# A change to a kernel

A Trainium2 kernel in Tile for eight cores. Each change is traced through the code before it is run; then its result is given, and at the end why.

## The inputs

From the reference program:

~~~python
kernel_name = 'mk_decoder_preln_d1_seqx_r4_7b2e3e'
~~~

The reference program's inputs, by name, type and shape, before any split over the cores:

~~~text
x: bfloat16 [4, 512, 512]
ctx_512: bfloat16 [4, 1601, 128]
L0_attn_wq: bfloat16 [512, 512]
L0_attn_bq: bfloat16 [512]
L0_attn_wk: bfloat16 [512, 512]
L0_attn_bk: bfloat16 [512]
L0_attn_wv: bfloat16 [512, 512]
L0_attn_bv: bfloat16 [512]
L0_attn_wo: bfloat16 [512, 512]
L0_attn_bo: bfloat16 [512]
L0_xattn_Wq: bfloat16 [512, 512]
L0_xattn_Wkv_expand: bfloat16 [1024, 128]
L0_xattn_Wout: bfloat16 [512, 512]
L0_ffn_proj1: bfloat16 [2048, 512]
L0_ffn_proj1_bias: bfloat16 [2048]
L0_ffn_proj2: bfloat16 [512, 2048]
L0_ffn_proj2_bias: bfloat16 [512]
L0_ffn_gate_w: bfloat16 [512, 8]
~~~

## The kernel

This version passes the check below.

~~~python
from contextlib import ExitStack
import concourse.bass as bass
from concourse import mybir
from concourse.libnrt import PhysicalAddress
from concourse.replica_groups import get_dma_mask_from_physical, logical_to_physical_core_id
BF = mybir.dt.bfloat16
F32 = mybir.dt.float32
I32 = mybir.dt.int32
AF = mybir.ActivationFunctionType
ALU = mybir.AluOpType
AX = mybir.AxisListType
ET = mybir.EngineType
P = 128
H = 16
SCALE = 1.0 / (32.0 ** 0.5)
EPS = 1e-5
RZ_LO, RZ_HI = 1e-28, 1e28
NEG = -3e38
def input_shard_spec():
    return {
        "x": (("core_a", "core_b"), None, None),
        "ctx_512": (("core_a", "core_b"), None, None),
    }
def kernel(tc, ins, outs):
    nc = tc.nc
    out = outs[0]
    x, ctx = ins["x"], ins["ctx_512"]
    with ExitStack() as es:
        wp = es.enter_context(tc.tile_pool(name="w", bufs=1))
        sb = es.enter_context(tc.tile_pool(name="sb", bufs=2))
        attn_scope = es.enter_context(ExitStack())
        ap = attn_scope.enter_context(tc.tile_pool(name="ap", bufs=1))
        early_scope = es.enter_context(ExitStack())
        wa = early_scope.enter_context(tc.tile_pool(name="wa", bufs=1))
        ps_s = es.enter_context(tc.tile_pool(name="ps_s", bufs=3, space=bass.MemoryType.PSUM))
        ps_p = es.enter_context(tc.tile_pool(name="ps_p", bufs=2, space=bass.MemoryType.PSUM))
        def pp(shape=(P, 512), dt=F32):
            return ps_p.tile(list(shape), dt, name="pp")
        def ss(shape=(P, 2, 512), dt=F32):
            return ps_s.tile(list(shape), dt, name="ss")
        xv = x[0].rearrange("(t i p) d -> i t p d", p=2, t=2)
        xin = [wa.tile([P, 2, 512], BF, name=f"xin{t}") for t in range(2)]
        for t in (1, 0):
            nc.sync.dma_start(out=xin[t][:, 0, :], in_=xv[:, t, 0])
            nc.scalar.dma_start(out=xin[t][:, 1, :], in_=xv[:, t, 1])
        def wT(pool, name, src, rows, cols):
            t = pool.tile([P, cols // P, rows], BF, name=name)
            nc.sync.dma_start_transpose(out=t[:], in_=src)
            return t
        def colbias16(name, src, n):
            b16 = wp.tile([P, n // P], BF, name=name)
            with nc.allow_non_contiguous_dma(reason="small bias"):
                nc.sync.dma_start(out=b16[:], in_=src.rearrange("(m p) -> p m", p=P))
            return b16
        def rowbias(name, src):
            b16 = wp.tile([P, 512], BF, name=name)
            nc.sync.dma_start(out=b16[:], in_=src.unsqueeze(0).to_broadcast([P, 512]))
            return b16
        wkT = wT(wa, "wkT", ins["L0_attn_wk"][:, :], 512, 512)
        bq = colbias16("bq", ins["L0_attn_bq"][:], 512)
        wqT = wT(wa, "wqT", ins["L0_attn_wq"][:, :], 512, 512)
        bv = rowbias("bv", ins["L0_attn_bv"][:])
        wvT = wT(wa, "wvT", ins["L0_attn_wv"][:, :], 512, 512)
        ctxT = wT(wp, "ctxT", ctx[0, 0:512, :], 512, 128)
        wkvT = wT(wp, "wkvT", ins["L0_xattn_Wkv_expand"][:, :], 1024, 128)
        bo = rowbias("bo", ins["L0_attn_bo"][:])
        woT = wT(wp, "woT", ins["L0_attn_wo"][:, :], 512, 512)
        w2qT = wT(wp, "w2qT", ins["L0_xattn_Wq"][:, :], 512, 512)
        w2oT = wT(wp, "w2oT", ins["L0_xattn_Wout"][:, :], 512, 512)
        p1b16 = colbias16("p1b16", ins["L0_ffn_proj1_bias"][:], 2048)
        p2b = rowbias("p2b", ins["L0_ffn_proj2_bias"][:])
        bk = colbias16("bk", ins["L0_attn_bk"][:], 512)
        p1T = wT(wp, "p1T", ins["L0_ffn_proj1"][:, :], 2048, 512)
        p2T = wT(wp, "p2T", ins["L0_ffn_proj2"][:, :], 512, 2048)
        par_v = nc.vector.snap(nc.vector.partition_id() % 2)
        par_g = nc.gpsimd.snap(nc.gpsimd.partition_id() % 2)
        onesf = wp.tile([P, P], F32, name="onesf")
        nc.vector.memset(onesf[:], 1.0)
        mhalf = wp.tile([P, 1], F32, name="mhalf")
        nc.vector.memset(mhalf[:], -0.5)
        warm = wp.tile([P, 1], F32, name="warm")
        nc.scalar.activation(warm[:], onesf[:, 0:1], AF.Exp)
        ident = wp.tile([P, P], BF, name="ident")
        nc.gpsimd.affine_select(out=ident[:], in_=onesf[:], pattern=[[-1, P]], base=0, channel_multiplier=1,
                                compare_op=ALU.is_equal, fill=0.0)
        vaug = wp.tile([P, 4, H, 33], BF, name="vaug")
        v2aug = wp.tile([P, 4, H, 33], BF, name="v2aug")
        nc.vector.memset(vaug[:, :, :, 32:33], 1.0)
        nc.vector.memset(v2aug[:, :, :, 32:33], 1.0)
        onesb = wp.tile([P, 1], BF, name="onesb")
        nc.vector.memset(onesb[:], 1.0)
        zero = wp.tile([P, 512], BF, name="zero")
        nc.gpsimd.memset(zero[:], 0.0)
        junk = pp()
        masks = wp.tile([P, 2, 64], BF, name="masks")
        rzs = wp.tile([P, 64], F32, name="rzs")
        for p_ in range(2):
            nc.gpsimd.affine_select(out=masks[:, p_, :], in_=onesf[:, 0:64], pattern=[[2, 64]], base=p_,
                                    channel_multiplier=-1, compare_op=ALU.is_ge, fill=0.0)
        m2 = wp.tile([P, 2, 64], BF, name="m2")
        for a in range(2):
            nc.gpsimd.tensor_copy(m2[:, a, :], masks[:, bass.ds(par_g, 1), :].rearrange("p o f -> p (o f)"))
        def ln_stats(src, tag, bufs=2):
            st = sb.tile([P, 6], F32, name="st" + tag, bufs=bufs)
            nc.vector.bn_stats(out=st[:], in_=src)
            mv = sb.tile([P, 2], F32, name="mv" + tag, bufs=bufs)
            nc.vector.bn_aggr(out=mv[:], in_=st[:])
            ve = sb.tile([P, 1], F32, name="ve" + tag, bufs=bufs)
            nc.vector.tensor_scalar(ve[:], mv[:, 1:2], EPS, None, op0=ALU.add)
            rs = sb.tile([P, 1], F32, name="rs" + tag, bufs=bufs)
            nc.gpsimd.tensor_tensor(rs[:], ve[:], mhalf[:], op=ALU.pow)
            return mv, rs
        def keep_warm(ps, n):
            for _ in range(n):
                nc.tensor.matmul(ps, zero[:, 0:P], zero[:], start=True, stop=True, skip_group_check=True)
        def ln_first(srcs_):
            mk = lambda shape, dt, nm: [sb.tile(shape, dt, name=nm, bufs=4) for _ in range(4)]
            st, mv = mk([P, 6], F32, "sta"), mk([P, 2], F32, "mva")
            ve, rs, nb = mk([P, 1], F32, "vea"), mk([P, 1], F32, "rsa"), mk([P, 1], F32, "nba")
            h = mk([P, 512], BF, "ha")
            def aggr(ii):
                for i in ii:
                    nc.vector.bn_aggr(out=mv[i][:], in_=st[i][:])
                for i in ii:
                    nc.vector.tensor_scalar(ve[i][:], mv[i][:, 1:2], EPS, None, op0=ALU.add)
                    nc.gpsimd.tensor_tensor(rs[i][:], ve[i][:], mhalf[:], op=ALU.pow)
            def scale_act(i):
                nc.vector.tensor_scalar(nb[i][:], mv[i][:, 0:1], rs[i][:], -1.0, op0=ALU.mult, op1=ALU.mult)
                nc.scalar.activation(h[i][:], srcs_[i], AF.Identity, bias=nb[i][:], scale=rs[i][:])
            nc.vector.bn_stats(out=st[0][:], in_=srcs_[0])
            nc.vector.bn_stats(out=st[1][:], in_=srcs_[1])
            aggr((0, 1))
            nc.vector.bn_stats(out=st[2][:], in_=srcs_[2])
            scale_act(0)
            nc.vector.bn_stats(out=st[3][:], in_=srcs_[3])
            scale_act(1)
            aggr((2, 3))
            for i in (2, 3):
                nc.vector.tensor_scalar(h[i][:], srcs_[i], mv[i][:, 0:1], rs[i][:], op0=ALU.subtract, op1=ALU.mult)
            return h
        def ln_apply(src, stats, tag, bufs=2):
            mv, rs = stats
            h = sb.tile([P, 512], BF, name="h" + tag, bufs=bufs)
            for a in range(2):
                nc.vector.tensor_scalar(h[:, 256 * a:256 * a + 256], src[:, 256 * a:256 * a + 256], mv[:, 0:1], rs[:],
                                        op0=ALU.subtract, op1=ALU.mult)
            return h
        def h_transpose(h, dstT, evac):
            pt = pp((P, 4, P), BF)
            for k in range(4):
                nc.tensor.transpose(pt[:, k, :], h[:, k * P:(k + 1) * P], ident[:])
            if evac is None:
                return lambda: nc.vector.tensor_copy(dstT, pt[:])
            if evac == "act":
                nc.scalar.copy(dstT, pt[:])
            else:
                nc.vector.tensor_copy(dstT, pt[:])
        def ln(src, tag):
            return ln_apply(src, ln_stats(src, tag), tag)
        hAB = [wa.tile([P, 2, 4, P], BF, name=f"hAB{t}") for t in range(2)]
        hown = [wa.tile([P, 4, P], BF, name=f"hown{t}") for t in range(2)]
        kT = wp.tile([P, 4, 512], BF, name="kT")
        k2T = wp.tile([P, 4, 512], BF, name="k2T")
        qT = [wp.tile([P, 4, P], BF, name=f"qT{t}") for t in range(2)]
        q2T = [wp.tile([P, 4, P], BF, name=f"q2T{t}") for t in range(2)]
        xown = [wp.tile([P, 512], BF, name=f"xown{t}") for t in range(2)]
        x2 = [wp.tile([P, 512], F32, name=f"x2_{t}") for t in range(2)]
        x3b = [wp.tile([P, 512], F32, name=f"x3b{t}") for t in range(2)]
        gT = [wp.tile([P, 16, P], BF, name=f"gT{t}") for t in range(2)]
        p1b = wp.tile([P, 16], F32, name="p1b")
        pieces = [(1, 0, 512), (0, 0, 256), (0, 256, 256)]
        mine = [wp.tile([P, n], BF, name=f"mine{i}") for i, (t, c0, n) in enumerate(pieces)]
        every = [wp.tile([P, 8, n], BF, name=f"every{i}") for i, (t, c0, n) in enumerate(pieces)]
        def hj(j):
            return hAB[j // 2][:, j % 2]
        def bcol(b):
            return b[:].unsqueeze(2).to_broadcast([P, 4, P])
        def proj_T(w, rhs, dst, bias, evac="dve", big=False, warm=0):
            ps = ss((P, 4, P)) if big else pp((P, 4, P))
            keep_warm(ps[:].rearrange("p a b -> p (a b)"), warm)
            for m in range(4):
                for k in range(4):
                    nc.tensor.matmul(ps[:, m, :], w[:, k, m * P:(m + 1) * P], rhs[:, k, :], start=k == 0, stop=k == 3)
            if bias is not None:
                nc.vector.tensor_tensor(dst, ps[:], bcol(bias), op=ALU.add)
            elif evac == "act":
                nc.scalar.copy(dst, ps[:])
            else:
                nc.vector.tensor_copy(dst, ps[:])
        def proj_k_half(ps, g, t):
            for k in range(4):
                nc.tensor.matmul(ps[:, 2 * t:2 * t + 2, :], wkT[:, k, g * P:(g + 1) * P], hAB[t][:, :, k, :],
                                 start=k == 0, stop=k == 3, skip_group_check=True)
        def proj_k_out(ps, g):
            nc.vector.tensor_copy(kT[:, g, :], ps[:].rearrange("p j q -> p (j q)"))
        def proj_k(g):
            ps = pp((P, 4, P))
            proj_k_half(ps, g, 1)
            proj_k_half(ps, g, 0)
            proj_k_out(ps, g)
        def proj_q(t, g):
            ps = pp((P, P))
            for k in range(4):
                nc.tensor.matmul(ps[:], wqT[:, k, g * P:(g + 1) * P], hown[t][:, k, :], start=k == 0, stop=k == 3)
            nc.vector.tensor_scalar(qT[t][:, g, :], ps[:], bqf[:, g:g + 1], None, op0=ALU.add)
        def proj_q0(a):
            ps = pp((P, 2, P))
            for i in range(2):
                g = 2 * a + i
                for k in range(4):
                    nc.tensor.matmul(ps[:, i, :], wqT[:, k, g * P:(g + 1) * P], hown[0][:, k, :], start=k == 0, stop=k == 3)
            return lambda: nc.vector.tensor_tensor(qT[0][:, 2 * a:2 * a + 2, :], ps[:],
                                                   bqf[:, 2 * a:2 * a + 2].unsqueeze(2).to_broadcast([P, 2, P]), op=ALU.add)
        def proj_v(j):
            ps = pp()
            for k in range(4):
                nc.tensor.matmul(ps[:], hj(j)[:, k, :], wvT[:, k, :], start=k == 0, stop=k == 3)
            return lambda: nc.vector.tensor_tensor(vaug[:, j, :, 0:32], ps[:].rearrange("p (h d) -> p h d", d=32),
                                                   bv[:].rearrange("p (h d) -> p h d", d=32), op=ALU.add)
        def k2_pair(a):
            ps = ss()
            for i in range(2):
                m = 2 * a + i
                nc.tensor.matmul(ps[:, i, :], wkvT[:, 0, m * P:(m + 1) * P], ctxT[:, 0, :], start=True, stop=True)
            nc.scalar.copy(k2T[:, 2 * a:2 * a + 2, :], ps[:])
        def v2_pair(a):
            ps = ss()
            for i in range(2):
                t = 2 * a + i
                nc.tensor.matmul(ps[:, i, :], ctxT[:, 0, t * P:(t + 1) * P], wkvT[:, 0, 512:1024], start=True, stop=True)
            src = ps[:].rearrange("p t (h d) -> p t h d", d=32)
            dst = v2aug[:, 2 * a:2 * a + 2, :, 0:32]
            for i in range(2):
                nc.scalar.copy(dst[:, i], src[:, i])
        SELF = [(j, 0, j * P, P) for j in range(4)]
        CROSS = [[(1, 64, 0, 64), (0, 0, 64, P)],
                 [(3, 64, 0, 64), (2, 0, 64, P), (0, 0, 192, P), (1, 0, 320, P)]]
        PVORD = [[1, 0], [3, 2, 0, 1]]
        def scores(g, qT_, kT_, blocks, dst, off):
            tiles = [ss(), ss()]
            width = blocks[-1][2] + blocks[-1][3]
            for (j, q0, c0, w) in blocks:
                for h in range(4):
                    nc.tensor.matmul(tiles[h // 2][:, h % 2, c0:c0 + w], kT_[32 * h:32 * h + 32, g, j * P:(j + 1) * P],
                                     qT_[32 * h:32 * h + 32, g, q0:q0 + w], start=True, stop=True, skip_group_check=True)
            for a in range(2):
                nc.scalar.activation(dst[:, 2 * a:2 * a + 2, off:off + width], tiles[a][:, :, 0:width], AF.Exp, scale=SCALE)
        def s_self(t, g):
            pT = ap.tile([P, 4, 512], BF, name="pT", bufs=7)
            scores(g, qT[t], kT, SELF, pT, 0)
            return pT
        def s_cross(t, g):
            dst = pT2[t][g]
            scores(g, q2T[t], k2T, CROSS[t], dst, 64)
            return dst
        def mask(t, *gs):
            for g in gs:
                dst = pT2[t][g]
                mb = m2[:].rearrange("p a f -> p (a f)").unsqueeze(1).to_broadcast([P, 4, P])
                nc.vector.tensor_tensor(dst[:, :, 64:192], dst[:, :, 64:192], mb, op=ALU.mult)
        def pv(t, gs, pTs_, v_, order, ob, zc, warm=0):
            bank = pp()
            keep_warm(bank[:], warm)
            m = len(gs)
            ps = bank[:, 0:132 * m].rearrange("p (h d) -> p h d", d=33)
            n = len(order)
            for gi, g in enumerate(gs):
                for h in range(4):
                    for i, j in enumerate(order):
                        nc.tensor.matmul(ps[:, 4 * gi + h, :], pTs_[t, g][:, h, i * P:(i + 1) * P],
                                         v_[:, j, 4 * g + h, :], start=i == 0, stop=i == n - 1)
            def evac():
                rz = rzs[:, zc + 4 * gs[0]:zc + 4 * (gs[0] + m)]
                nc.vector.reciprocal(rz, ps[:, :, 32])
                nc.vector.tensor_tensor(ob[:, gs[0]:gs[0] + m].rearrange("p g h d -> p (g h) d"), ps[:, :, 0:32],
                                        rz.unsqueeze(2).to_broadcast([P, 4 * m, 32]), op=ALU.mult)
            return evac
        def o_transpose(ob, defer=False):
            pt = pp((P, 4, P), BF)
            obf = ob[:].rearrange("p g h d -> p (g h d)")
            for k in range(4):
                nc.tensor.transpose(pt[:, k, :], obf[:, k * P:(k + 1) * P], ident[:])
            oT = sb.tile([P, 4, P], BF, name="oT")
            evac = lambda: nc.vector.tensor_copy(oT[:], pt[:])
            if defer:
                return oT, evac
            evac()
            return oT
        def o_proj(oT, w, res, dst, warm=0):
            ps = pp()
            keep_warm(ps[:], warm)
            for k in range(4):
                nc.tensor.matmul(ps[:], oT[:, k, :], w[:, k, :], start=k == 0, stop=k == 3)
            nc.vector.tensor_tensor(dst[:], ps[:], res[:], op=ALU.add)
        def o2_mm(oT, warm=0):
            ps = pp()
            keep_warm(ps[:], warm)
            for k in range(4):
                nc.tensor.matmul(ps[:], oT[:, k, :], w2oT[:, k, :], start=k == 0, stop=k == 3)
            return ps
        def x3_out(t, ps):
            nc.vector.tensor_tensor(x3[t][:], ps[:], x2[t][:], op=ALU.add)
        def res_mm(t, big):
            ps = ss((P, 512)) if big else pp()
            nc.tensor.matmul(ps[:], ident[:], xown[t][:], start=True, stop=False)
            nc.tensor.matmul(ps[:], ident[:], bo[:], start=False, stop=False)
            return ps
        def o_mm(ps, oT):
            for k in range(4):
                nc.tensor.matmul(ps[:], oT[:, k, :], woT[:, k, :], start=False, stop=k == 3)
        def o_proj_res(ps, oT, t):
            o_mm(ps, oT)
            return ln(ps[:], "b")
        def new_ob(nm):
            return sb.tile([P, 4, 4, 32], BF, name="ob" + nm)
        def ffn_up(t, h3T_, q0, q1):
            for quad in range(q0, q1):
                ps = ss((P, 4, P))
                for mm in range(4):
                    m = 4 * quad + mm
                    for k in range(4):
                        nc.tensor.matmul(ps[:, mm, :], p1T[:, k, m * P:(m + 1) * P], h3T_[:, k, :], start=k == 0, stop=k == 3)
                for mm in range(4):
                    m = 4 * quad + mm
                    nc.scalar.activation(gT[t][:, m, :], ps[:, mm, :], AF.Gelu, bias=p1b[:, m:m + 1])
        def ffn_down(t, c0, n, between=None):
            ps = ss((P, n))
            for k in range(16):
                if k == 12 and between is not None:
                    between()
                nc.tensor.matmul(ps[:], gT[t][:, k, :], p2T[:, k, c0:c0 + n], start=k == 0, stop=k == 15)
            return ps
        bqf = wp.tile([P, 4], F32, name="bqf")
        def own(t):
            nc.vector.tensor_copy(hown[t][:], hAB[t][:, bass.ds(par_v, 1)].rearrange("p o k q -> p (o k) q"))
        S4 = [0, 1, 2, 3]
        with tc.manual_schedule(engines={ET.PE, ET.DVE, ET.Activation, ET.Pool}):
            for i in range(12):
                nc.tensor.matmul(junk[:], zero[:, 0:P], zero[:], start=True, stop=True)
            TOK = [2, 3, 0, 1]
            srcs = [xin[j // 2][:, j % 2, :] for j in TOK]
            hs = ln_first(srcs)
            h_transpose(hs[0], hj(TOK[0]), "act")
            h_transpose(hs[1], hj(TOK[1]), "act")
            own(1)
            nc.vector.tensor_copy(bqf[:], bq[:])
            h_transpose(hs[2], hj(TOK[2]), "act")
            h_transpose(hs[3], hj(TOK[3]), "dve")
        ob = [new_ob("a0"), new_ob("a1")]
        ob2 = [new_ob("b0"), new_ob("b1")]
        h2T = [sb.tile([P, 4, P], BF, name="h2T") for _ in range(2)]
        h3T = [sb.tile([P, 4, P], BF, name="h3T") for _ in range(2)]
        x3 = [sb.tile([P, 512], F32, name="x3") for _ in range(2)]
        pTs, c = {}, {}
        def S(t, g):
            pTs[t, g] = s_self(t, g)
        def S2(t, g):
            c[t, g] = s_cross(t, g)
        def pv1(t, *gs, warm=0):
            return pv(t, gs, pTs, vaug, S4, ob[t], 16 * t, warm)
        def pv2(t, *gs, warm=0):
            return pv(t, gs, c, v2aug, PVORD[t], ob2[t], 32 + 16 * t, warm)
        def q2_half(t, a):
            ps = pp((P, 2, P))
            for i in range(2):
                m = 2 * a + i
                for k in range(4):
                    nc.tensor.matmul(ps[:, i, :], w2qT[:, k, m * P:(m + 1) * P], h2T[t][:, k, :], start=k == 0, stop=k == 3)
            return lambda: nc.vector.tensor_copy(q2T[t][:, 2 * a:2 * a + 2, :], ps[:])
        def x2_out(t, r):
            nc.vector.tensor_copy(x2[t][:], r[:])
        with tc.manual_schedule(engines={ET.PE, ET.DVE, ET.Activation, ET.Pool}):
            psk = [ss((P, 4, P)) for _ in range(2)]
            proj_k_half(psk[0], 0, 1)
            proj_k_half(psk[1], 1, 1)
            proj_q(1, 0)
            proj_k_half(psk[0], 0, 0)
            proj_k_out(psk[0], 0)
            proj_q(1, 1)
            proj_k_half(psk[1], 1, 0)
            proj_k_out(psk[1], 1)
            S(1, 0)
            proj_k(2)
            proj_q(1, 2)
            S(1, 1)
            own(0)
            proj_k(3)
            proj_q(1, 3)
            S(1, 2)
            e = proj_v(0)
            e()
            e = proj_q0(0)
            S(1, 3)
            e()
            e = proj_v(1)
            S(0, 0)
            e()
            e = proj_v(2)
            f = proj_q0(1)
            e()
            f()
            S(0, 1)
            e = proj_v(3)
            nc.gpsimd.tensor_copy(p1b[:], p1b16[:])
            for t in (1, 0):
                nc.gpsimd.tensor_copy(xown[t][:], xin[t][:, bass.ds(par_g, 1), :].rearrange("p o d -> p (o d)"))
            early_scope.close()
            cross_scope = es.enter_context(ExitStack())
            ac = cross_scope.enter_context(tc.tile_pool(name="ac", bufs=1))
            pT2 = [[ac.tile([P, 4, 256 * (t + 1)], BF, name=f"pT2_{t}_{g}") for g in range(4)] for t in range(2)]
            for t in (1, 0):
                for g in range(4):
                    nc.gpsimd.memset(pT2[t][g][:, :, 0:64], 0.0)
            S(0, 2)
            e()
            e = pv1(1, 0, 1)
            f = pv1(1, 2, 3)
            e()
            f()
            S(0, 3)
            oT, e = o_transpose(ob[1], True)
            r1 = res_mm(1, True)
            e()
            o_mm(r1, oT)
            k2_pair(0)
            e = pv1(0, 0, 1)
            st = ln_stats(r1[:], "b")
            e()
            h = ln_apply(r1[:], st, "b")
            k2_pair(1)
            f = pv1(0, 2, 3)
            v2_pair(0)
            e = h_transpose(h, h2T[1][:], None)
            f()
            e()
            x2_out(1, r1)
            e = q2_half(1, 0)
            f = q2_half(1, 1)
            e()
            f()
            oT, e = o_transpose(ob[0], True)
            e()
            S2(1, 0)
            r0 = res_mm(0, False)
            o_mm(r0, oT)
            S2(1, 1)
            v2_pair(1)
            st = ln_stats(r0[:], "b")
            mask(1, 0)
            h = ln_apply(r0[:], st, "b")
            S2(1, 2)
            e = h_transpose(h, h2T[0][:], None)
            e()
            mask(1, 1)
            x2_out(0, r0)
            g = pv2(1, 0, 1)
            e = q2_half(0, 0)
            g()
            f = q2_half(0, 1)
            S2(1, 3)
            e()
            mask(1, 2)
            f()
            S2(0, 0)
            g = pv2(1, 2)
            mask(1, 3)
            g()
            S2(0, 1)
            g = pv2(1, 3)
            g()
            oT = o_transpose(ob2[1])
            mask(0, 0)
            ps = o2_mm(oT)
            S2(0, 2)
            mask(0, 1)
            x3_out(1, ps)
            st = ln_stats(x3[1][:], "c")
            mask(0, 2)
            S2(0, 3)
            nc.gpsimd.tensor_tensor(x3b[1][:], x3[1][:], p2b[:], op=ALU.add)
            e = pv2(0, 0, 1, warm=1)
            h = ln_apply(x3[1][:], st, "c")
            nc.scalar.preload_act_table(AF.Gelu)
            f = h_transpose(h, h3T[1][:], None)
            mask(0, 3)
            e()
            f()
            e = pv2(0, 2, 3, warm=1)
            ffn_up(1, h3T[1], 0, 1)
            e()
            ffn_up(1, h3T[1], 1, 2)
            oT = o_transpose(ob2[0])
            ffn_up(1, h3T[1], 2, 3)
            ps = o2_mm(oT)
            x3_out(0, ps)
            ffn_up(1, h3T[1], 3, 4)
            h = ln(x3[0][:], "c")
            nc.gpsimd.tensor_tensor(x3b[0][:], x3[0][:], p2b[:], op=ALU.add)
            nc.gpsimd.tensor_copy(every[0][:, 0, 0:1], x3b[0][:, 0:1])
            okt = wp.tile([P, 64], F32, name="okt")
            nc.vector.tensor_scalar(okt[:], rzs[:], RZ_LO, None, op0=ALU.is_gt)
            nc.vector.scalar_tensor_tensor(okt[:], rzs[:], RZ_HI, okt[:], op0=ALU.is_lt, op1=ALU.mult)
            okm = wp.tile([P, 1], BF, name="okm")
            nc.vector.tensor_reduce(okm[:], okt[:], axis=AX.X, op=ALU.min)
            fl = pp((P, 1))
            flag = wp.tile([1, 1], I32, name="flag")
            nc.tensor.matmul(fl[0:1, :], okm[:], onesb[:], start=True, stop=True)
            nc.vector.tensor_scalar(flag[:], fl[0:1, :], 127.5, None, op0=ALU.is_lt)
            psA = ffn_down(1, 0, 512, between=lambda: h_transpose(h, h3T[0][:], "dve"))
            nc.vector.tensor_tensor(mine[0][:], psA[:], x3b[1][:], op=ALU.add)
            ffn_up(0, h3T[0], 0, 4)
            psBC = [ffn_down(0, 0, 256), ffn_down(0, 256, 256)]
        cross_scope.close()
        attn_scope.close()
        bad = nc.values_load(flag[0:1, 0:1], min_val=0, max_val=1)
        scope = dict(locals())
        with tc.If(bad > 0, preferred_fallthrough_block=False):
            with tc.tile_pool(name="fb", bufs=1) as fb:
                exact_attention(nc, fb, scope)
        ov = out[:, :, :].rearrange("b (t i p) d -> t i b p d", p=2, t=2)
        with tc.collective(replica_groups=[list(range(8))], shared_outs=[e[:] for e in every], sems=len(pieces)) as cc:
            for i in (1, 2):
                c0 = pieces[i][1]
                nc.vector.tensor_tensor(mine[i][:], psBC[i - 1][:], x3b[0][:, c0:c0 + 256], op=ALU.add)
            for arm in tc.SwitchCoreId([ET.Pool, ET.SP], n=512):
                node = arm.node_id_4
                rank = arm.logical % 8
                base = arm.logical - rank
                root = logical_to_physical_core_id(base, node)
                if rank:
                    pa = PhysicalAddress.from_phys(root, node_id=node)
                    mask = get_dma_mask_from_physical(int(arm) % 128, root)
                    for i in range(len(pieces)):
                        cc.remote_dma(every[i][:, rank, :], mine[i][:], remote_sem=cc.sems[i], pid=pa.pnc,
                                      routing_id=pa.rid, dma_engine_mask=mask)
                else:
                    total = sum(
                        bin(get_dma_mask_from_physical(logical_to_physical_core_id(base + r, node), root)).count("1")
                        for r in range(1, 8))
                    cc.wait_entry_barrier(synchronizes=[e[:] for e in every])
                    for i, (t, c0, n) in enumerate(pieces):
                        nc.gpsimd.tensor_copy(every[i][:, 0, :], mine[i][:])
                        cc.wait_inc(cc.sems[i], total, acquire=[every[i][:]])
                        ev = every[i][:].rearrange("i (b p) d -> i b p d", p=2)
                        if n == 512:
                            nc.sync.dma_start(out=ov[t], in_=ev)
                        else:
                            for p_ in range(2):
                                nc.sync.dma_start(out=ov[t, :, :, p_, c0:c0 + n], in_=ev[:, :, p_, :])
def exact_attention(nc, fb, v):
    pp, ss = v["pp"], v["ss"]
    ident, par_v = v["ident"], v["par_v"]
    def attention(t, qT_, kT_, v_, tmap, negm, ob):
        for hd in range(H):
            g, r = hd // 4, 32 * (hd % 4)
            s = ss((P, 512))
            nc.tensor.matmul(s[:], qT_[r:r + 32, g, :], kT_[r:r + 32, g, :], start=True, stop=True)
            src = s[:]
            if negm is not None:
                sm = fb.tile([P, 512], F32, name="fsm")
                nc.vector.tensor_tensor(sm[:], src, negm, op=ALU.add)
                src = sm[:]
            mx = fb.tile([P, 1], F32, name="fmx")
            nc.vector.tensor_reduce(mx[:], src, axis=AX.X, op=ALU.max)
            nm = fb.tile([P, 1], F32, name="fnm")
            nc.vector.tensor_scalar(nm[:], mx[:], -SCALE, None, op0=ALU.mult)
            pn = fb.tile([P, 512], BF, name="fpn")
            nc.scalar.activation(pn[:], src, AF.Exp, scale=SCALE, bias=nm[:])
            pt = ss((P, 4, P), BF)
            for k in range(4):
                nc.tensor.transpose(pt[:, k, :], pn[:, k * P:(k + 1) * P], ident[:])
            pT = fb.tile([P, 4, P], BF, name="fpT")
            nc.vector.tensor_copy(pT[:], pt[:])
            o = pp((P, 33))
            for j in range(4):
                nc.tensor.matmul(o[:], pT[:, j, :], v_[:, tmap[j], hd, :], start=j == 0, stop=j == 3)
            rz = fb.tile([P, 1], F32, name="frz")
            nc.vector.reciprocal(rz[:], o[:, 32:33])
            nc.vector.tensor_scalar(ob[:, g, hd % 4, :], o[:, 0:32], rz[:], None, op0=ALU.mult)
    kTb = fb.tile([P, 4, 512], BF, name="kTb")
    nc.vector.tensor_tensor(kTb[:], v["kT"][:], v["bk"][:].unsqueeze(2).to_broadcast([P, 4, 512]), op=ALU.add)
    for t in (1, 0):
        negs = fb.tile([P, 2, 512], BF, name="fnegs")
        for p_ in range(2):
            nc.gpsimd.affine_select(out=negs[:, p_, :], in_=v["zero"][:], pattern=[[-1, 512]], base=256 * t + p_,
                                    channel_multiplier=2, compare_op=ALU.is_ge, fill=NEG)
        negm = fb.tile([P, 512], BF, name="fnegm")
        nc.vector.tensor_copy(negm[:], negs[:, bass.ds(par_v, 1), :].rearrange("p o f -> p (o f)"))
        ob = fb.tile([P, 4, 4, 32], BF, name="fob")
        attention(t, v["qT"][t], kTb, v["vaug"], [0, 1, 2, 3], None, ob)
        r = v["res_mm"](t, False)
        h = v["o_proj_res"](r, v["o_transpose"](ob), t)
        v["x2_out"](t, r)
        h2T = fb.tile([P, 4, P], BF, name="fh2T")
        v["h_transpose"](h, h2T[:], "dve")
        v["proj_T"](v["w2qT"], h2T, v["q2T"][t][:], None)
        ob = fb.tile([P, 4, 4, 32], BF, name="fob")
        attention(t, v["q2T"][t], v["k2T"], v["v2aug"], [0, 1, 2, 3], negm[:], ob)
        x3 = fb.tile([P, 512], F32, name="x3")
        v["o_proj"](v["o_transpose"](ob), v["w2oT"], v["x2"][t], x3)
        h3T = fb.tile([P, 4, P], BF, name="fh3T")
        v["h_transpose"](v["ln"](x3[:], "c"), h3T[:], "dve")
        nc.gpsimd.tensor_tensor(v["x3b"][t][:], x3[:], v["p2b"][:], op=ALU.add)
        v["ffn_up"](t, h3T, 0, 4)
        ps = v["ffn_down"](t, 0, 512)
        if t:
            nc.vector.tensor_tensor(v["mine"][0][:], ps[:], v["x3b"][t][:], op=ALU.add)
        else:
            for i in range(2):
                nc.vector.tensor_copy(v["psBC"][i][:], ps[:, 256 * i:256 * i + 256])
~~~

## The check

Each version is built for the chip and then run in the instruction-level simulator with its race detector on. The run must end, and the outputs must be finite and agree with the reference within bounds. A version can fail by a data race, a semaphore race, a deadlock, NaN or inf, wrong values, a read of memory that it has not written, or a refusal by the build. The simulator fills memory that was never written with NaN and refuses most reads of bytes that still belong to an earlier tile. Tile gives a tile its slot at its first write; tiles of one tag take their slots in the order in which the code first writes them, while other ready work may be reordered; a deadlock over slots is found when the kernel is built.

## Change 1, to the kernel above

~~~diff
--- before.py
+++ after.py
@@ -16,6 +16,7 @@
 EPS = 1e-5
 RZ_LO, RZ_HI = 1e-28, 1e28
 NEG = -3e38
+F, L = 0, 1
 def input_shard_spec():
     return {
         "x": (("core_a", "core_b"), None, None),
@@ -40,7 +41,7 @@
             return ps_s.tile(list(shape), dt, name="ss")
         xv = x[0].rearrange("(t i p) d -> i t p d", p=2, t=2)
         xin = [wa.tile([P, 2, 512], BF, name=f"xin{t}") for t in range(2)]
-        for t in (1, 0):
+        for t in (F, L):
             nc.sync.dma_start(out=xin[t][:, 0, :], in_=xv[:, t, 0])
             nc.scalar.dma_start(out=xin[t][:, 1, :], in_=xv[:, t, 1])
         def wT(pool, name, src, rows, cols):
@@ -168,7 +169,7 @@
         x3b = [wp.tile([P, 512], F32, name=f"x3b{t}") for t in range(2)]
         gT = [wp.tile([P, 16, P], BF, name=f"gT{t}") for t in range(2)]
         p1b = wp.tile([P, 16], F32, name="p1b")
-        pieces = [(1, 0, 512), (0, 0, 256), (0, 256, 256)]
+        pieces = [(F, 0, 512), (L, 0, 256), (L, 256, 256)]
         mine = [wp.tile([P, n], BF, name=f"mine{i}") for i, (t, c0, n) in enumerate(pieces)]
         every = [wp.tile([P, 8, n], BF, name=f"every{i}") for i, (t, c0, n) in enumerate(pieces)]
         def hj(j):
@@ -195,21 +196,21 @@
             nc.vector.tensor_copy(kT[:, g, :], ps[:].rearrange("p j q -> p (j q)"))
         def proj_k(g):
             ps = pp((P, 4, P))
-            proj_k_half(ps, g, 1)
-            proj_k_half(ps, g, 0)
+            proj_k_half(ps, g, F)
+            proj_k_half(ps, g, L)
             proj_k_out(ps, g)
         def proj_q(t, g):
             ps = pp((P, P))
             for k in range(4):
                 nc.tensor.matmul(ps[:], wqT[:, k, g * P:(g + 1) * P], hown[t][:, k, :], start=k == 0, stop=k == 3)
             nc.vector.tensor_scalar(qT[t][:, g, :], ps[:], bqf[:, g:g + 1], None, op0=ALU.add)
-        def proj_q0(a):
+        def proj_ql(a):
             ps = pp((P, 2, P))
             for i in range(2):
                 g = 2 * a + i
                 for k in range(4):
-                    nc.tensor.matmul(ps[:, i, :], wqT[:, k, g * P:(g + 1) * P], hown[0][:, k, :], start=k == 0, stop=k == 3)
-            return lambda: nc.vector.tensor_tensor(qT[0][:, 2 * a:2 * a + 2, :], ps[:],
+                    nc.tensor.matmul(ps[:, i, :], wqT[:, k, g * P:(g + 1) * P], hown[L][:, k, :], start=k == 0, stop=k == 3)
+            return lambda: nc.vector.tensor_tensor(qT[L][:, 2 * a:2 * a + 2, :], ps[:],
                                                    bqf[:, 2 * a:2 * a + 2].unsqueeze(2).to_broadcast([P, 2, P]), op=ALU.add)
         def proj_v(j):
             ps = pp()
@@ -237,14 +238,16 @@
                  [(3, 64, 0, 64), (2, 0, 64, P), (0, 0, 192, P), (1, 0, 320, P)]]
         PVORD = [[1, 0], [3, 2, 0, 1]]
         def scores(g, qT_, kT_, blocks, dst, off):
-            tiles = [ss(), ss()]
             width = blocks[-1][2] + blocks[-1][3]
+            n = 2 if width <= 256 else 1
+            tiles = [ss((P, 2 * n, 512 // n)) for _ in range(2 // n)]
             for (j, q0, c0, w) in blocks:
-                for h in range(4):
-                    nc.tensor.matmul(tiles[h // 2][:, h % 2, c0:c0 + w], kT_[32 * h:32 * h + 32, g, j * P:(j + 1) * P],
+                for h in (0, 2, 1, 3):
+                    nc.tensor.matmul(tiles[h // (2 * n)][:, h % (2 * n), c0:c0 + w],
+                                     kT_[32 * h:32 * h + 32, g, j * P:(j + 1) * P],
                                      qT_[32 * h:32 * h + 32, g, q0:q0 + w], start=True, stop=True, skip_group_check=True)
-            for a in range(2):
-                nc.scalar.activation(dst[:, 2 * a:2 * a + 2, off:off + width], tiles[a][:, :, 0:width], AF.Exp, scale=SCALE)
+            for a, tl in enumerate(tiles):
+                nc.scalar.activation(dst[:, 2 * n * a:2 * n * a + 2 * n, off:off + width], tl[:, :, 0:width], AF.Exp, scale=SCALE)
         def s_self(t, g):
             pT = ap.tile([P, 4, 512], BF, name="pT", bufs=7)
             scores(g, qT[t], kT, SELF, pT, 0)
@@ -337,12 +340,12 @@
         with tc.manual_schedule(engines={ET.PE, ET.DVE, ET.Activation, ET.Pool}):
             for i in range(12):
                 nc.tensor.matmul(junk[:], zero[:, 0:P], zero[:], start=True, stop=True)
-            TOK = [2, 3, 0, 1]
+            TOK = [2 * F, 2 * F + 1, 2 * L, 2 * L + 1]
             srcs = [xin[j // 2][:, j % 2, :] for j in TOK]
             hs = ln_first(srcs)
             h_transpose(hs[0], hj(TOK[0]), "act")
             h_transpose(hs[1], hj(TOK[1]), "act")
-            own(1)
+            own(F)
             nc.vector.tensor_copy(bqf[:], bq[:])
             h_transpose(hs[2], hj(TOK[2]), "act")
             h_transpose(hs[3], hj(TOK[3]), "dve")
@@ -371,132 +374,132 @@
             nc.vector.tensor_copy(x2[t][:], r[:])
         with tc.manual_schedule(engines={ET.PE, ET.DVE, ET.Activation, ET.Pool}):
             psk = [ss((P, 4, P)) for _ in range(2)]
-            proj_k_half(psk[0], 0, 1)
-            proj_k_half(psk[1], 1, 1)
-            proj_q(1, 0)
-            proj_k_half(psk[0], 0, 0)
+            proj_k_half(psk[0], 0, F)
+            proj_k_half(psk[1], 1, F)
+            proj_q(F, 0)
+            proj_k_half(psk[0], 0, L)
             proj_k_out(psk[0], 0)
-            proj_q(1, 1)
-            proj_k_half(psk[1], 1, 0)
+            proj_q(F, 1)
+            proj_k_half(psk[1], 1, L)
             proj_k_out(psk[1], 1)
-            S(1, 0)
+            S(F, 0)
             proj_k(2)
-            proj_q(1, 2)
-            S(1, 1)
-            own(0)
+            proj_q(F, 2)
+            S(F, 1)
+            own(L)
             proj_k(3)
-            proj_q(1, 3)
-            S(1, 2)
+            proj_q(F, 3)
+            S(F, 2)
             e = proj_v(0)
             e()
-            e = proj_q0(0)
-            S(1, 3)
+            e = proj_ql(0)
+            S(F, 3)
             e()
             e = proj_v(1)
-            S(0, 0)
+            S(L, 0)
             e()
             e = proj_v(2)
-            f = proj_q0(1)
+            f = proj_ql(1)
             e()
             f()
-            S(0, 1)
+            S(L, 1)
             e = proj_v(3)
             nc.gpsimd.tensor_copy(p1b[:], p1b16[:])
-            for t in (1, 0):
+            for t in (F, L):
                 nc.gpsimd.tensor_copy(xown[t][:], xin[t][:, bass.ds(par_g, 1), :].rearrange("p o d -> p (o d)"))
             early_scope.close()
             cross_scope = es.enter_context(ExitStack())
             ac = cross_scope.enter_context(tc.tile_pool(name="ac", bufs=1))
             pT2 = [[ac.tile([P, 4, 256 * (t + 1)], BF, name=f"pT2_{t}_{g}") for g in range(4)] for t in range(2)]
-            for t in (1, 0):
+            for t in (F, L):
                 for g in range(4):
                     nc.gpsimd.memset(pT2[t][g][:, :, 0:64], 0.0)
-            S(0, 2)
-            e()
-            e = pv1(1, 0, 1)
-            f = pv1(1, 2, 3)
+            S(L, 2)
+            e()
+            e = pv1(F, 0, 1)
+            f = pv1(F, 2, 3)
             e()
             f()
-            S(0, 3)
-            oT, e = o_transpose(ob[1], True)
-            r1 = res_mm(1, True)
-            e()
-            o_mm(r1, oT)
+            S(L, 3)
+            rF = res_mm(F, True)
+            oT, e = o_transpose(ob[F], True)
+            e()
+            e = pv1(L, 0, 1)
+            e()
+            o_mm(rF, oT)
+            f = pv1(L, 2, 3)
+            st = ln_stats(rF[:], "b")
+            f()
             k2_pair(0)
-            e = pv1(0, 0, 1)
-            st = ln_stats(r1[:], "b")
-            e()
-            h = ln_apply(r1[:], st, "b")
             k2_pair(1)
-            f = pv1(0, 2, 3)
+            oT, e = o_transpose(ob[L], True)
+            hF = ln_apply(rF[:], st, "b")
+            e()
+            rL = res_mm(L, True)
+            e = h_transpose(hF, h2T[F][:], None)
+            e()
             v2_pair(0)
-            e = h_transpose(h, h2T[1][:], None)
+            o_mm(rL, oT)
+            x2_out(F, rF)
+            e = q2_half(F, 0)
+            st = ln_stats(rL[:], "b")
+            e()
+            f = q2_half(F, 1)
             f()
-            e()
-            x2_out(1, r1)
-            e = q2_half(1, 0)
-            f = q2_half(1, 1)
-            e()
+            v2_pair(1)
+            S2(F, 0)
+            S2(F, 1)
+            mask(F, 0)
+            hL = ln_apply(rL[:], st, "b")
+            mask(F, 1)
+            S2(F, 2)
+            e = h_transpose(hL, h2T[L][:], None)
+            e()
+            S2(F, 3)
+            x2_out(L, rL)
+            mask(F, 2)
+            e = q2_half(L, 0)
+            e()
+            f = q2_half(L, 1)
             f()
-            oT, e = o_transpose(ob[0], True)
-            e()
-            S2(1, 0)
-            r0 = res_mm(0, False)
-            o_mm(r0, oT)
-            S2(1, 1)
-            v2_pair(1)
-            st = ln_stats(r0[:], "b")
-            mask(1, 0)
-            h = ln_apply(r0[:], st, "b")
-            S2(1, 2)
-            e = h_transpose(h, h2T[0][:], None)
-            e()
-            mask(1, 1)
-            x2_out(0, r0)
-            g = pv2(1, 0, 1)
-            e = q2_half(0, 0)
-            g()
-            f = q2_half(0, 1)
-            S2(1, 3)
-            e()
-            mask(1, 2)
+            S2(L, 0)
+            mask(F, 3)
+            e = pv2(F, 0, 1)
+            e()
+            e = pv2(F, 2, 3)
+            e()
+            S2(L, 1)
+            oT = o_transpose(ob2[F])
+            ps = o2_mm(oT)
+            mask(L, 0)
+            x3_out(F, ps)
+            st = ln_stats(x3[F][:], "c")
+            S2(L, 2)
+            mask(L, 1)
+            h = ln_apply(x3[F][:], st, "c")
+            nc.gpsimd.tensor_tensor(x3b[F][:], x3[F][:], p2b[:], op=ALU.add)
+            e = pv2(L, 0, 1, warm=1)
+            f = h_transpose(h, h3T[F][:], None)
             f()
-            S2(0, 0)
-            g = pv2(1, 2)
-            mask(1, 3)
-            g()
-            S2(0, 1)
-            g = pv2(1, 3)
-            g()
-            oT = o_transpose(ob2[1])
-            mask(0, 0)
+            e()
+            S2(L, 3)
+            mask(L, 2)
+            nc.scalar.preload_act_table(AF.Gelu)
+            e = pv2(L, 2, warm=1)
+            e()
+            ffn_up(F, h3T[F], 0, 1)
+            mask(L, 3)
+            e = pv2(L, 3)
+            e()
+            ffn_up(F, h3T[F], 1, 2)
+            oT = o_transpose(ob2[L])
+            ffn_up(F, h3T[F], 2, 3)
             ps = o2_mm(oT)
-            S2(0, 2)
-            mask(0, 1)
-            x3_out(1, ps)
-            st = ln_stats(x3[1][:], "c")
-            mask(0, 2)
-            S2(0, 3)
-            nc.gpsimd.tensor_tensor(x3b[1][:], x3[1][:], p2b[:], op=ALU.add)
-            e = pv2(0, 0, 1, warm=1)
-            h = ln_apply(x3[1][:], st, "c")
-            nc.scalar.preload_act_table(AF.Gelu)
-            f = h_transpose(h, h3T[1][:], None)
-            mask(0, 3)
-            e()
-            f()
-            e = pv2(0, 2, 3, warm=1)
-            ffn_up(1, h3T[1], 0, 1)
-            e()
-            ffn_up(1, h3T[1], 1, 2)
-            oT = o_transpose(ob2[0])
-            ffn_up(1, h3T[1], 2, 3)
-            ps = o2_mm(oT)
-            x3_out(0, ps)
-            ffn_up(1, h3T[1], 3, 4)
-            h = ln(x3[0][:], "c")
-            nc.gpsimd.tensor_tensor(x3b[0][:], x3[0][:], p2b[:], op=ALU.add)
-            nc.gpsimd.tensor_copy(every[0][:, 0, 0:1], x3b[0][:, 0:1])
+            x3_out(L, ps)
+            ffn_up(F, h3T[F], 3, 4)
+            h = ln(x3[L][:], "c")
+            nc.gpsimd.tensor_tensor(x3b[L][:], x3[L][:], p2b[:], op=ALU.add)
+            nc.gpsimd.tensor_copy(every[0][:, 0, 0:1], x3b[L][:, 0:1])
             okt = wp.tile([P, 64], F32, name="okt")
             nc.vector.tensor_scalar(okt[:], rzs[:], RZ_LO, None, op0=ALU.is_gt)
             nc.vector.scalar_tensor_tensor(okt[:], rzs[:], RZ_HI, okt[:], op0=ALU.is_lt, op1=ALU.mult)
@@ -506,10 +509,10 @@
             flag = wp.tile([1, 1], I32, name="flag")
             nc.tensor.matmul(fl[0:1, :], okm[:], onesb[:], start=True, stop=True)
             nc.vector.tensor_scalar(flag[:], fl[0:1, :], 127.5, None, op0=ALU.is_lt)
-            psA = ffn_down(1, 0, 512, between=lambda: h_transpose(h, h3T[0][:], "dve"))
-            nc.vector.tensor_tensor(mine[0][:], psA[:], x3b[1][:], op=ALU.add)
-            ffn_up(0, h3T[0], 0, 4)
-            psBC = [ffn_down(0, 0, 256), ffn_down(0, 256, 256)]
+            psA = ffn_down(F, 0, 512, between=lambda: h_transpose(h, h3T[L][:], "dve"))
+            nc.vector.tensor_tensor(mine[0][:], psA[:], x3b[F][:], op=ALU.add)
+            ffn_up(L, h3T[L], 0, 4)
+            psBC = [ffn_down(L, 0, 256), ffn_down(L, 256, 256)]
         cross_scope.close()
         attn_scope.close()
         bad = nc.values_load(flag[0:1, 0:1], min_val=0, max_val=1)
@@ -521,7 +524,7 @@
         with tc.collective(replica_groups=[list(range(8))], shared_outs=[e[:] for e in every], sems=len(pieces)) as cc:
             for i in (1, 2):
                 c0 = pieces[i][1]
-                nc.vector.tensor_tensor(mine[i][:], psBC[i - 1][:], x3b[0][:, c0:c0 + 256], op=ALU.add)
+                nc.vector.tensor_tensor(mine[i][:], psBC[i - 1][:], x3b[L][:, c0:c0 + 256], op=ALU.add)
             for arm in tc.SwitchCoreId([ET.Pool, ET.SP], n=512):
                 node = arm.node_id_4
                 rank = arm.logical % 8
@@ -579,7 +582,7 @@
             nc.vector.tensor_scalar(ob[:, g, hd % 4, :], o[:, 0:32], rz[:], None, op0=ALU.mult)
     kTb = fb.tile([P, 4, 512], BF, name="kTb")
     nc.vector.tensor_tensor(kTb[:], v["kT"][:], v["bk"][:].unsqueeze(2).to_broadcast([P, 4, 512]), op=ALU.add)
-    for t in (1, 0):
+    for t in (F, L):
         negs = fb.tile([P, 2, 512], BF, name="fnegs")
         for p_ in range(2):
             nc.gpsimd.affine_select(out=negs[:, p_, :], in_=v["zero"][:], pattern=[[-1, 512]], base=256 * t + p_,
@@ -603,7 +606,7 @@
         nc.gpsimd.tensor_tensor(v["x3b"][t][:], x3[:], v["p2b"][:], op=ALU.add)
         v["ffn_up"](t, h3T, 0, 4)
         ps = v["ffn_down"](t, 0, 512)
-        if t:
+        if t == F:
             nc.vector.tensor_tensor(v["mine"][0][:], ps[:], v["x3b"][t][:], op=ALU.add)
         else:
             for i in range(2):
~~~

### Trace

1. The diff, hunk by hunk.
 - Constants `F, L = 0, 1` are added at module level.
 - The `xin` loads run in order 0, 1.
 - `pieces` becomes `[(0,0,512),(1,0,256),(1,256,256)]`.
 - `proj_k` takes halves F then L, and `proj_q0` becomes `proj_ql` on `hown[L]`, `qT[L]`.
 - `scores` chooses `n` from `width`, allocates `2 // n` tiles of tag `ss`, and visits heads in order 0, 2, 1, 3.
 - `TOK` becomes `[0,1,2,3]`, with `own(F)` first.
 - The main schedule is reordered: `rF` and `rL` both sit in `ss`, and the `pv1`, `pv2`, `S2` and `mask` calls move.
 - The tail (`psA`, `psBC`, `mine`, `x3b`) and the fallback use F and L.

2. Are the new names right? `kernel` assigns neither `F` nor `L`, so both resolve to module globals, also inside `exact_attention`. `TOK` gives `hj(0)`, `hj(1)` = `hAB[0]` before `own(F)` reads `hAB[0]`. `own(L)` precedes `proj_ql(0)`, which reads `hown[1]`. That closes.

3. Do the outputs still match their rows? `mine[0]` gets `psA` for t=0 plus `x3b[0]`, and `pieces[0]` sends it to `ov[0]`. `mine[1]` and `mine[2]` get `psBC` for t=1 plus `x3b[1]`, bound for `ov[1]`. The fallback tests `t == F`. The masks keep `base=256 * t + p_` and `CROSS[t]`, indexed by the true t. No swap of values is found.

4. `proj_k` accumulation: F writes `ps[:, 0:2, :]` with k=0..3 complete before L starts on `ps[:, 2:4, :]` in the same bank. The second start clears bits but not data, as the Trainium skill's PSUM page states, and F's half receives no later add. Closed.

5. Could the `ss` slots deadlock? `ps_s` has three slots of two banks. S(L,3) takes two and its Exps release them; `rF` takes the third until `x2_out(F, rF)`. `k2_pair(0)` and `k2_pair(1)` use the other two, then `rL` takes one, leaving one for `v2_pair(0)`. `rF` is released before `v2_pair(1)`. S2(F,0) to S2(F,3) need one tile each beside `rL`. S2(L,0), which needs two, follows `x2_out(L, rL)`. Slots come from a free pool, so no earlier instruction is waited on by a later one. Closed.

6. `pp` has two slots. After S(L,2), `e()` ends `proj_v(3)`; the two `pv1(F, ...)` calls then hold two and both are evacuated. After that each `pp` tile is evacuated before the next, except `pv2(L, 0, 1)` plus `h_transpose`, which are two, closed by `f()` and `e()`. `psA` is in `ss`, while its `between` transpose needs one `pp` tile. Closed.

7. Are the moved reads preceded by their writes? `pT` has seven slots; S(L,3) is the eighth use and follows `pv1(F, 0, 1)`, the reader of the first. `pv2(F, 2, 3)` follows `mask(F, 3)`. `pv2(L, 0, 1)` follows `mask(L, 1)`; `pv2(L, 2)` follows `mask(L, 2)`; `pv2(L, 3)` follows `mask(L, 3)`. Each `o_transpose` follows its evacuations. `v2_pair(1)` precedes every `pv2`. The late lambda over `h` sees `ln(x3[L])`. Nothing unwritten is read.

8. `scores` with SELF: width is 384 + 128 = 512, so n=1 and two `(P, 2, 512)` tiles. Each head's region is 512 fp32 = 2 KiB, one bank. Heads 0, 2, 1, 3 land in four different banks. CROSS[1] has width 320 + 128 = 448, again n=1 and a bank per head.

9. `scores` with CROSS[0]: width is 64 + 128 = 192, so n=2 and one `(P, 4, 256)` tile of 4 KiB, two banks. A head's region is now 256 fp32 = 1 KiB. Head 0 covers bytes 0-1023 and head 1 bytes 1024-2047, both in the first bank; heads 2 and 3 share the second. The Exp reads `tl[:, :, 0:192]`, all written by blocks c0 = 0 (w=64) and c0 = 64 (w=128), into `dst[:, 0:4, 64:256]`. Shapes and coverage agree.

10. What orders head 0 against head 1? The operands are `kT_[32 * h:32 * h + 32, ...]`, so K = 32 and head h sits in row tile 32h. The Trainium skill's TensorE page says matmuls in different row groups run concurrently, with starts about 4 ns apart. Its PSUM page says different row tiles may not access one PSUM bank at the same time, that software must synchronize them, and that such writes raise the collision error at four or more columns.

11. First trip of CROSS[0], g=0, block (1, 64, 0, 64): head 0 writes bank 0 columns 0-63 from row tile 0; head 2 writes bank 1 from row tile 64; head 1 writes bank 0 columns 256-319 from row tile 32; head 3 writes bank 1 from row tile 96. Output partitions are all 128, so bank and quadrants coincide.

12. Does the order 0, 2, 1, 3 separate heads 0 and 1? Only one matmul stands between them. A 64-column stream takes about 27 ns warm or 53 ns cold, plus the array drain, while two row-tile starts take about 8 ns. Head 0 can still be writing when head 1 writes. Completing in program order does not prevent overlapping accesses.

13. Middle and last trips: block (0, 0, 64, 128) at g=1 or g=3 repeats the pair with 128 columns, a longer overlap. No wait lies between, since both are PE instructions and Tile gives them queue order only, which does not suffice across row tiles. The removed form had a whole bank per head, so this exposure is new.

14. Weighing: naming, slots, masks and output routing all close. The remaining fault is heads 0/1 and 2/3 sharing a bank from different row tiles in all four S2(F, g). The forecast is a PSUM bank conflict; the doubt is whether the simulator regards the alternating order as enough.

Verdict before the run: it fails with a data race (chance of passing: 36 in 100).

### Result

The version failed with a data race.

~~~text
concourse.bass_interp.WorkerRaceCondition: Worker process crashed during simulation: 1 (exit code 1), 2 (exit code 1), 3 (exit code 1), 4 (exit code 1), 5 (exit code 1), 6 (exit code 1), 7 (exit code 1), 8 (exit code 1)
Worker 1 raised bass_rust.PsumBankConflict: PSUM bank conflict (core 0): PE WRITE(ss_835) and the earlier PE WRITE(ss_835) both use PSUM bank 2, partitions 0-31, and nothing orders them: the earlier instruction is PE instruction #826 and engine PE is only synchronized with PE instructions through #804. PSUM collision: two Tensor Engine matmuls from different row tiles (stationary operands at SBUF partitions 0 and 32, tiling mode 32x128) write the same PSUM bank quadrant (partitions 0-127 and 0-127) without ordering. The PE array runs different row tiles of one tiling mode concurrently; on trn2 [cut]
Prior Instruction I-836 :  PE Matmult wait:S[Activation_88]>=26 out=[dt.float32@ss_835_set:[[1024, 128], [1, 64]]] in=[dt.bfloat16@q2T0_186_set+64:[[512, 32], [1, 64]], dt.bfloat16@k2T_183_set+128:[[2048, 32], [1, 128]]] start_tensor_calc=True stop_tensor_calc=True tile_size=(32, 128) tile_position=(0, 0) ldweights=False  layer=timed_kernel
Current Instruction I-838 :  PE Matmult out=[dt.float32@ss_835_set+256:[[1024, 128], [1, 64]]] in=[dt.bfloat16@q2T0_186_set+16448:[[512, 32], [1, 64]], dt.bfloat16@k2T_183_set+65664:[[2048, 32], [1, 128]]] start_tensor_calc=True stop_tensor_calc=True tile_size=(32, 128) tile_position=(32, 0) ldweights=False  layer=timed_kernel
Prior Instruction Traceback:
File "kernel.py", line 450, in kernel
S2(F, 0)
File "kernel.py", line 361, in S2
c[t, g] = s_cross(t, g)
File "kernel.py", line 257, in s_cross
scores(g, q2T[t], k2T, CROSS[t], dst, 64)
File "kernel.py", line 246, 
~~~

## Trying a fix

Step 11 found this: in S2(F, 0), I-836 is head 0 (tile_position (0, 0), offset 0) and I-838 is head 1 (tile_position (32, 0), offset 256), both in bank 2 of ss_835. Each row tile needs its own bank, so n must stay 1.

~~~diff
--- before.py
+++ after.py
@@ -240,5 +240,5 @@
         def scores(g, qT_, kT_, blocks, dst, off):
             width = blocks[-1][2] + blocks[-1][3]
-            n = 2 if width <= 256 else 1
+            n = 1
             tiles = [ss((P, 2 * n, 512 // n)) for _ in range(2 // n)]
             for (j, q0, c0, w) in blocks:
~~~

With n = 1 every head has a 2 KiB bank, so blocks of different heads never share one; the new head order and schedule stay. The risk is slots: each S2(F, g) now takes two ss tiles beside rL, exactly three, with rF released before and the Exps freeing earlier pairs. S2(L, 0) follows x2_out(L, rL). A fault in the reordered tail, hidden so far, remains possible but none is found. Chance of passing: 88 in 100.

The patched version passed the check.

The pass confirms that a bank per head ends the conflict and that the two `ss` tiles of each `S2(F, g)` fit beside `rL`; the patched version was not run on a chip. It cures the fault and gives up `CROSS[0]`'s packing into one tile with one Exp. "n must stay 1" is too strong: real waits between the row tiles would also do. Restoring only `tiles = [ss(), ss()]` would not mend it: with `n = 2` the index `tiles[h // (2 * n)][:, h % (2 * n), ...]` would still look for four heads in the first tile, which has room for two.

## Why change 1 failed

The deciding rule stands in the Trainium skill's PSUM page: matmuls from different row tiles of one tiling mode may not write one bank × quadrant without ordering, and queue order does not supply it. Before the change `tiles[h // 2][:, h % 2, ...]` gave each head 512 fp32, a whole bank. A chip would be harmed too: the page measured error 1004 for such writes at four or more columns. This kernel on a chip: not run.

The trace in hindsight. The forecast before the first run was right. Steps 9 to 13 decided it, and they hold.

Step 5 has one false phrase: "no earlier instruction is waited on by a later one". Three `ss` slots make later tiles wait on earlier releases; `rL`, for example, is the fourth request beside `rF` and the two `k2_pair` tiles, so it needs one of their copies finished. Its finding of no slot deadlock is unaffected. Its count of one tile for each of `S2(F, 0)` to `S2(F, 3)` holds for the failing version; the patched version takes two each and still fits.

The result settles the doubt left in step 14: alternating the heads does not count as ordering. The patched version keeps the head order 0, 2, 1, 3 and passes, so that order was not the fault.

To carry over. When score tiles are packed so that several heads share a PSUM bank, compute the bank of each head and the start partition of its operands: 32-row heads at different partitions are different row tiles, and issuing another matmul between them does not order their writes.
